# A change to a kernel

A Trainium2 kernel in raw Bass. Each change is traced through the code before it is run; then its result is given, and at the end why.

## The kernel

This version passes the check below. Parts that the changes do not touch are left out, as marked.

~~~python
from contextlib import ExitStack
import concourse.bass as bass
from concourse import mybir
ALU = mybir.AluOpType
ACT = mybir.ActivationFunctionType
AX = mybir.AxisListType
F32 = mybir.dt.float32
I32 = mybir.dt.int32
F32R = mybir.dt.float32r
T = 128
D = 256
DC = D // 128
# ... lines 13 to 36 left out
        self.used = self.banks = self.used_fast = 0
# ... lines 38 to 40 left out
        for sem in Stage.resting:
# ... lines 42 to 46 left out
    def sb(self, name, shape, dt=F32):
        n = 1
        for d in shape[1:]:
            n *= d
        if dt == F32R:
            assert self.used_fast + n <= self.fast, f"{self.name}: no room for {name}"
            v = self.fast_arena[0:shape[0], self.used_fast:self.used_fast + n]
            self.used_fast += n
        else:
            assert self.used + n <= self.arena_size, f"{self.name}: no room for {name}"
            v = self.arena[0:shape[0], self.used:self.used + n]
            self.used += n
            if dt != F32:
                v = v.bitcast(dt)
        names = "abcd"[:len(shape) - 1]
        if len(names) > 1:
            v = v.rearrange(f"p ({' '.join(names)}) -> p {' '.join(names)}", **dict(zip(names, shape[1:])))
        return v
    def ps(self, name, banks=1):
        at = self.banks
        self.banks += banks
        assert self.banks <= 8, f"{self.name}: no bank for {name}"
        return self.psum[:, at, :] if banks == 1 else self.psum[:, at:at + banks, :]
    def sem(self, name):
        if name not in self.sems:
            self.sems[name] = self.nc.alloc_semaphore(f"{self.name}_{name}")
        return self.sems[name]
# ... lines 74 to 85 left out
def linker(eng, sem, base=0):
    count = [0]
    def link(ins):
        count[0] += 1
        ins.then_inc(sem, 1)
        eng.wait_ge(sem, base + count[0])
    link.count = count
    return link
def dve_moments(dve, link, src, st, mv, eps, done, again=None):
# ... lines 95 to 113 left out
    link(dve.scalar_tensor_tensor(out=r, in0=half, scalar=1.5, in1=r, op0=ALU.add, op1=ALU.mult))
    dve.tensor_scalar(dst, src, mv[:, 0:1], r, ALU.subtract, ALU.mult).then_inc(done, 1)
    dve.wait_ge(done, 1)
class NormX:
    def __init__(self, s, x, ident, ps):
        self.s, self.x, self.ident, self.ps = s, x, ident, ps
        self.st, self.mv = s.sb("x_st", [128, 6]), s.sb("x_mv", [128, 4])
        self.xn, self.xnT = s.sb("xn", [128, D]), s.sb("xnT", [128, DC, T])
    def dve(self, dve, link):
        s = self.s
        dve_moments(dve, link, self.x[:, :], self.st[:, :], self.mv, 1e-5, s.sem("x_var"))
        dve_rescale(dve, link, self.xn[:, :], self.x[:, :], self.mv, s.sem("x_var"), s.sem("x_std"), s.sem("xn"))
        dve.wait_ge(s.sem("xnT_ps"), 1)
        dve.tensor_copy(self.xnT[:, :, :], self.ps[:, 0:D].rearrange("p (c t) -> p c t", c=DC)).then_inc(s.sem("xnT"), 1)
    def act(self, act):
        s = self.s
        act.wait_ge(s.sem("x_var"), 1)
        act.activation(self.mv[:, 2:3], self.mv[:, 1:2], ACT.Sqrt).then_inc(s.sem("x_std"), 1)
    def pe(self, pe):
        s = self.s
        pe.wait_ge(s.sem("xn"), 1)
        for c in range(DC):
            mm = pe.transpose(self.ps[:, c * 128:(c + 1) * 128], self.xn[:, c * 128:(c + 1) * 128], self.ident[:, :])
        mm.then_inc(s.sem("xnT_ps"), 1)
def cols(ps, c=DC):
    return ps[:, 0:c * 128].rearrange("p (c t) -> p c t", c=c)
def finish(eng, ins, sem, n=1):
    ins.then_inc(sem, 1)
    eng.wait_ge(sem, n)
def pe_transposes(pe, ps, src, ident, n=DC):
    for c in range(n):
        mm = pe.transpose(ps[:, c * 128:(c + 1) * 128], src[:, c * 128:(c + 1) * 128], ident[:, :])
    return mm
def pe_dense(pe, out, lhsT, rhs, n=DC):
    for c in range(n):
        mm = pe.matmul(out, lhsT(c), rhs(c), start=(c == 0), stop=(c == n - 1))
    return mm
# ... lines 151 to 156 left out
        self.A = A
        s.hand_on(A, "raw_in", "mean_in", "rstd_in", "wq_in", "wk_in", "wv_in")
    def sp(self, sp):
        A = self.A
        raw, mean, rstd, weights = first_parts(A)
        sp.dma_start(raw, A["ctxT"][:, :, 0:CH]).then_inc(A["sems"]["raw_in"], 16)
        for name, dst in (("mean", mean), ("rstd", rstd)):
            sp.dma_start(dst, A["ctx_" + name][0:CH].partition_broadcast(128)).then_inc(A["sems"][name + "_in"], 16)
        for name, dst in zip(("wq", "wk", "wv"), weights):
            sp.dma_start(dst, A["L1_xattn_" + name]).then_inc(A["sems"][name + "_in"], 16)
class ProjectedAttention:
    HD = 64
    RING = 8
    def __init__(self, s, H, A, prefix, ident, scale, keysT_dram, mask_dram=None, tail=None, parts_dram=None, side=None,
                 norm_dram=None, decay=None):
        self.s, self.H, self.A, self.prefix, self.ident, self.scale = s, H, A, prefix, ident, scale
        self.keysT_dram, self.mask_dram, self.tail, self.parts_dram = keysT_dram, mask_dram, tail, parts_dram
        self.side, self.norm_dram, self.decay = side, norm_dram, decay
        self.P, self.E = H // 2, H * self.HD
        self.N = NCH + (1 if tail is not None else 0)
        self.M = self.P * self.N
        E, P = self.E, self.P
# ... lines 179 to 199 left out
        self.outT, self.acc = s.sb("outT", [128, T]), s.sb("acc", [128, H, self.HD])
# ... lines 201 to 236 left out
        self.slot = {use: i % 2 for i, use in enumerate(uses)}
        self.before = {use: uses[i - 2] for i, use in enumerate(uses) if i >= 2}
# ... lines 239 to 261 left out
        for name, dst in (("wk", self.wk_raw), ("wq", self.wq_raw)):
            sp.dma_start(dst, self.A[self.prefix + name]).then_inc(self.s.sem(name + "_in"), 16)
# ... lines 264 to 293 left out
        for name, dst, src in (("mean", self.mean, self.norm_dram[0]), ("rstd", self.rstd, self.norm_dram[1])):
            sp.dma_start(dst[:, :], src[n * CH:(n + 1) * CH].partition_broadcast(128)).then_inc(self.s.sem(name + "_in"), 16)
# ... lines 296 to 303 left out
    def pe_queries(self, pe, nxT, nxT_sem, count=1):
# ... lines 305 to 329 left out
        ps = self.pe_slot(pe, "k", m, i)
# ... lines 331 to 334 left out
        lo, width = self.halves(n)[i]
# ... lines 336 to 349 left out
        ps = self.pe_slot(pe, *use)
# ... lines 351 to 367 left out
        for i, (lo, width) in enumerate(self.halves(n)):
# ... lines 369 to 418 left out
        pe.transpose(self.ps_o, self.outT[:, :], self.ident[:, :]).then_inc(s.sem("turn"), 1)
# ... lines 420 to 456 left out
        lo, width = self.halves(m // self.P)[i]
# ... lines 458 to 462 left out
        ps = self.ps_kv[self.slot[use]]
# ... lines 464 to 501 left out
        act.wait_ge(s.sem(name + "_in"), 16)
# ... lines 503 to 568 left out
        lo, width = self.halves(m // self.P)[i]
# ... lines 570 to 613 left out
        dve.wait_ge(s.sem("turn"), m + 1)
# ... lines 615 to 620 left out
                                     op0=ALU.mult, op1=ALU.add).then_inc(s.sem("acc"), 1)
# ... lines 622 to 650 left out
        dve.wait_ge(s.sem("acc"), 2 * self.M)
# ... lines 652 to 736 left out
        mm.then_inc(s.sem("out_ps"), 1)
# ... lines 738 to 746 left out
        self.s, self.A = s, A
# ... lines 748 to 756 left out
        self.total, self.beta = s.sb("side_total", [128, 2, 130]), s.sb("side_beta", [128, D])
# ... lines 758 to 771 left out
        s, A = self.s, self.A
        for dst, src in ((self.g, "L2_xattn_ln_gamma"), (self.b, "L2_xattn_ln_beta")):
# ... lines 774 to 829 left out
        link = linker(dve, s.sem("side_steps"), 14 * n)
# ... lines 831 to 846 left out
        link = linker(dve, s.sem("row_steps"))
# ... lines 848 to 922 left out
        self.s, self.A = s, A
# ... lines 924 to 975 left out
    for name, dst, src in rows:
        sp.dma_start(dst[:, :], A[src].partition_broadcast(128)).then_inc(s.sem(name + "_in"), 16)
# ... lines 978 to 981 left out
                       pattern=[[-1, 128]], channel_multiplier=1).then_inc(s.sem("ident"), 1)
    pool.wait_ge(s.sem("ident"), 1)
    hm = A["head_mask"]
    pool.memset(hm[:, :], 1.0).then_inc(s.sem("ones"), 1)
    pool.wait_ge(s.sem("ones"), 1)
# ... lines 987 to 996 left out
                       pattern=[[1, 128]], channel_multiplier=-1).then_inc(s.sem("causal"), 1)
    pool.iota(A["iota16"][:, :], [[1, 16]], base=0, channel_multiplier=0,
              allow_small_or_imprecise_dtypes=True).then_inc(s.sem("iota16"), 1)
    pool.memset(A["ones"][:, :], 1.0).then_inc(s.sem("ones3"), 1)
    pool.wait_ge(s.sem("causal"), 1)
    pool.wait_ge(s.sem("iota16"), 1)
    pool.wait_ge(s.sem("ones3"), 1)
def stage_l0_xattn(nc, A, x, ident):
    H = 16
# ... lines 1006 to 1013 left out
        nx, ny = NormX(s, x, ident, ps_a), RowNorm(s, "y", 1e-5)
# ... lines 1015 to 1031 left out
            pe.wait_ge(s.sem("ident"), 1)
            nx.pe(pe)
            pa.pe_queries(pe, nx.xnT, s.sem("xnT"))
# ... lines 1035 to 1066 left out
            dve.wait_ge(s.sem("out_ps"), 1)
# ... lines 1068 to 1075 left out
def stage_l1_xattn(nc, A, x, ident):
    H = 8
# ... lines 1078 to 1128 left out
            dve.wait_ge(s.sem("out_ps"), 1)
# ... lines 1130 to 1139 left out
        first = FirstExperts(s, A, "L2_ffn_", expert_buffers(A["ahead"]))
        wq, wd, g, b, bd, _, _ = small_weights(A)
# ... lines 1142 to 1147 left out
        nx, nq, ny = NormX(s, x, ident, ps_a), RowNorm(s, "nq", 1e-6), RowNorm(s, "ny", 1e-6)
# ... lines 1149 to 1162 left out
            pe.wait_ge(s.sem("xnT"), 1)
# ... lines 1164 to 1195 left out
                dve.wait_ge(s.sem(name + "_in"), 16)
# ... lines 1197 to 1218 left out
    sizes, places, at = (DC * D, DC * D, D, D, D, 3 * DC * D, DC * D), [], 0
# ... lines 1220 to 1222 left out
    wq, wd, g, b, bd, qkv, out = places
# ... lines 1224 to 1226 left out
        self.A = A
        s.hand_on(A, "wq_in", "wd_in", "g_in", "b_in", "bd_in", "w_qkv_in", "w_out_in")
    def sp(self, sp):
        A = self.A
        wq, wd, g, b, bd, qkv, out = small_weights(A)
        for name, dst, src in (("wq_in", wq, "L2_xattn_wq"), ("wd_in", wd, "L2_xattn_dense_w")):
            sp.dma_start(dst, A[src]).then_inc(A["sems"][name], 16)
        for name, dst, src in (("g_in", g, "L2_xattn_ln_gamma"), ("b_in", b, "L2_xattn_ln_beta"), ("bd_in", bd, "L2_xattn_dense_b")):
            sp.dma_start(dst, A[src].partition_broadcast(128)).then_inc(A["sems"][name], 16)
        for name, dst, src in (("w_qkv_in", qkv, "L2_attn_W_qkv"), ("w_out_in", out, "L2_attn_W_o")):
# ... lines 1237 to 1239 left out
        self.s, self.A = s, A
# ... lines 1241 to 1257 left out
def stage_l3_xattn(nc, A, x, ident):
    H, P, SEG, NS = 16, 8, 14, 7
    R = 8
    SEGS = [(0, 0, 2), (0, 2, 6), (0, 6, NCH)] + [(g, 0, NCH) for g in range(1, P)]
    size = [(c1 - c0) * CT // 2 for _, c0, c1 in SEGS]
    first = [sum(size[:i]) for i in range(len(SEGS) + 1)]
# ... lines 1264 to 1285 left out
        xn = flat("xn", D)
# ... lines 1287 to 1294 left out
        outT, acc = s.sb("outT", [128, T]), s.sb("acc", [128, H, 32])
# ... lines 1296 to 1395 left out
            def turn(i):
                b = slot["turn", i]
                wait_slot(pe, ("turn", i))
                pe.wait_ge(s.sem("outT"), i + 1)
                pe.transpose(ps_t[b][:, 0:T], outT[:, :], ident[:, :]).then_inc(s.sem("out_ps"), 1)
# ... lines 1401 to 1517 left out
            def turn(i):
                g, b, done = SEGS[i][0], slot["turn", i], sum(accs[:i])
                dve.wait_ge(s.sem("out_ps"), i + 1)
                mine = acc[:, 2 * g:2 * g + 2, :]
                parts = ps_t[b][:, 0:T].rearrange("p (h a e) -> p h a e", h=2, a=2)
                if accs[i] == 3:
                    dve.wait_ge(s.sem("alpha"), i)
                    dve.wait_ge(s.sem("acc"), done)
                    for a in range(2):
                        dve.scalar_tensor_tensor(out=acc[:, 2 * g + a, :], in0=acc[:, 2 * g + a, :], scalar=alpha[:, i - 1, a:a + 1],
                                                 in1=parts[:, 0, a, :], op0=ALU.mult, op1=ALU.add).then_inc(s.sem("acc"), 1)
                else:
                    dve.tensor_copy(mine, parts[:, 0, :, :]).then_inc(s.sem("acc"), 1)
                dve.wait_ge(s.sem("acc"), done + accs[i] - 1)
                dve.tensor_tensor(mine, mine, parts[:, 1, :, :], ALU.add).then_inc(s.sem("acc"), 1)
            def out(i):
                dve.wait_ge(s.sem("values"), first[i + 1])
                wait(dve, "out_ps", i)
                dve.tensor_copy(outT[:, :], ps_o[:, 0:T]).then_inc(s.sem("outT"), 1)
# ... lines 1537 to 1598 left out
class SmallHeads:
    H, HD = 16, 16
# ... lines 1601 to 1869 left out
def stage_l3_ffn(nc, A, x, ident):
    REG = 5
# ... lines 1872 to 2080 left out
class SlottedExperts:
    E, F, ROWS = 8, 1024, 32
# ... lines 2083 to 2103 left out
    def blocks(self, g):
        return range(4 * g, min(4 * g + 4, self.B))
# ... lines 2106 to 2133 left out
        def expert(b):
            return slice(b, b + 1) if b < self.E else bass.ds(spilled[b - self.E], 1)
# ... lines 2136 to 2145 left out
    def pool(self, pool):
        pool.iota(self.iota[:, :], [[1, self.B * self.ROWS]], base=1, channel_multiplier=0,
                  allow_small_or_imprecise_dtypes=True).then_inc(self.s.sem("slots"), 1)
# ... lines 2149 to 2166 left out
    def pe_turned(self, pe, g):
        s, R = self.s, self.rows(g)
# ... lines 2169 to 2189 left out
    def pe_back(self, pe):
        s = self.s
        pe.wait_ge(s.sem("gated"), 1)
        for g in range(self.G):
            R = self.rows(g)
            mm = pe.transpose(self.ps_k[0:R, g * T:(g + 1) * T], self.gated[:, g * T:g * T + R], self.ident[:, :])
        mm.then_inc(s.sem("back_ps"), 1)
    def pe_out(self, pe):
        s = self.s
        pe.wait_ge(s.sem("back"), self.G)
        for g in range(self.G):
            R = self.rows(g)
# ... lines 2202 to 2208 left out
    def act_group(self, act, g):
        s, R = self.s, self.rows(g)
# ... lines 2211 to 2216 left out
    def act_back(self, act):
        s = self.s
        act.wait_ge(s.sem("back_ps"), 1)
        for g in range(self.G):
            R = self.rows(g)
# ... lines 2222 to 2226 left out
    def dve_hidden(self, dve, g):
        s, R = self.s, self.rows(g)
# ... lines 2229 to 2235 left out
    def dve_down(self, dve, g):
        s, R = self.s, self.rows(g)
# ... lines 2238 to 2248 left out
def stage_l1_ffn(nc, A, x, ident):
    E, SPILL = 8, 3
    with Stage(nc, "l1f", held=HELD + SMALL) as s:
# ... lines 2252 to 2256 left out
        wr, br = s.sb("wr", [128, DC]), s.sb("br", [128, 1])
        key, fl, g8, q8, ab = (s.sb(n, [128, 1]) for n in ("key", "fl", "g8", "q8", "ab"))
        whole = s.sb("whole", [128, 1], I32)
        oh, mine, pl = s.sb("oh", [128, E]), s.sb("mine", [128, E]), s.sb("pl", [128, 1])
        fl32, z, slot = s.sb("fl32", [128, 1]), s.sb("z", [128, 1]), s.sb("slot", [128, 2])
        extra = s.sb("extra", [128, 4, 2 * E])
        over, past, tb = s.sb("over", [128, E]), s.sb("past", [128, SPILL, E]), s.sb("tb", [128, 1])
        count = s.sb("count", [128, SPILL])
        block = s.block()
        S = ex.static()
# ... lines 2267 to 2309 left out
        def _(dve):
# ... lines 2311 to 2336 left out
            upto = extra[:, 3, E:2 * E]
# ... lines 2338 to 2355 left out
def stage_l2_ffn(nc, A, x, ident):
    E = 8
    with Stage(nc, "l2f", held=HELD) as s:
# ... lines 2359 to 2364 left out
        sc, s2, oh = s.sb("sc", [128, E]), s.sb("s2", [128, E]), s.sb("oh", [128, 2, E])
        m, r = s.sb("m", [128, 2]), s.sb("r", [128, 4])
        ok, at, base, slot = s.sb("ok", [128, 2, E]), s.sb("at", [128, 2, E]), s.sb("base", [128, E]), s.sb("slot", [128, 2])
        other = s.sb("other", [128, E * ex.ROWS])
        block = s.block()
        S = ex.static()
# ... lines 2371 to 2375 left out
        def _(pe):
# ... lines 2377 to 2382 left out
            pe.matmul(ps_a[:, E:2 * E], A["ones"][:, :], oh[:, 0, :], start=False, stop=True,
                      skip_group_check=True).then_inc(s.sem("place_ps"), 1)
# ... lines 2385 to 2396 left out
        def _(act):
            nx.act(act)
            act.wait_ge(s.sem("shifted"), 1)
            act.activation(sc[:, :], sc[:, :], ACT.Exp, accum_out=r[:, 0:1]).then_inc(s.sem("exp"), 1)
# ... lines 2401 to 2408 left out
        def _(dve):
# ... lines 2410 to 2413 left out
            dve.tensor_scalar(sc[:, :], ps_k[:, 0:E], r[:, 1:2], None, ALU.subtract).then_inc(s.sem("shifted"), 1)
# ... lines 2415 to 2421 left out
            dve.sem_inc(s.sem("chosen"), 1)
# ... lines 2423 to 2425 left out
            dve.wait_ge(s.sem("place_ps"), 1)
            place = ps_a[:, 0:2 * E].rearrange("p (k e) -> p k e", k=2)
# ... lines 2428 to 2431 left out
            dve.wait_ge(s.sem("slots"), 1)
            link(dve.tensor_scalar(other[:, :], ex.iota[:, :], slot[:, 0:1], None, ALU.is_equal))
            finish(dve, dve.scalar_tensor_tensor(out=ex.disp[:, :], in0=ex.iota[:, :], scalar=slot[:, 1:2], in1=other[:, :],
                                                 op0=ALU.is_equal, op1=ALU.add), s.sem("disp"))
            link(dve.tensor_scalar(other[:, :], other[:, :], m[:, 0:1], None, ALU.mult))
            ex.dve_gathered(dve, 0, S, "xg")
            link(dve.tensor_scalar(ex.gated[:, :], ex.iota[:, :], slot[:, 1:2], m[:, 1:2], ALU.is_equal, ALU.mult))
            finish(dve, dve.tensor_tensor(ex.gated[:, :], ex.gated[:, :], other[:, :], ALU.add), s.sem("gated"))
            for g in range(2):
                ex.dve_hidden(dve, g)
                ex.dve_down(dve, g)
            ex.dve_out(dve, link)
def stage_l0_ffn(nc, A, x, ident):
    E, F = 16, 512
    FC = F // 128
    TWO_PI = 6.283185307179586
# ... lines 2448 to 2541 stand in the diff
                if n >= 2:
                    act.wait_ge(s.sem("y"), (n - 2) * 2 + 2)
                for j in range(2):
                    act.wait_ge(s.sem("freq_ps"), n * 2 + j + 1)
                    act.activation(pos[:, n % 2, j, :], ps_f[j][:, :], ACT.Relu).then_inc(s.sem("pos"), 1)
                for j in range(2):
                    act.wait_ge(s.sem("negabs"), n * 2 + j + 1)
                    act.activation(sp_[:, n % 2, j, :], sp_[:, n % 2, j, :], ACT.Exp).then_inc(s.sem("exp"), 1)
                if n >= 3:
                    act.wait_ge(s.sem("hid"), (n - 3) * 2 + 2)
                for j in range(2):
                    act.wait_ge(s.sem("mag_ps"), n * 2 + j + 1)
                    act.activation(mag[:, n % 3, j, :], ps_m[j][:, :], ACT.Tanh).then_inc(s.sem("tanh"), 1)
# ... lines 2555 to 2563 stand in the diff
                for j in range(2):
                    act.wait_ge(s.sem("angle"), n * 2 + j + 1)
                    act.activation(arg[:, j, :], arg[:, j, :], ACT.Sin, bias=quarter[:, 0:1]).then_inc(s.sem("cos"), 1)
                if n + 2 < PAIRS:
                    soft(n + 2)
            act.wait_ge(s.sem("ms"), 1)
            act.activation(r[:, 1:2], r[:, 2:3], ACT.Sqrt).then_inc(s.sem("rms"), 1)
        @block.vector
        def _(dve):
            def fold(n):
                k = n % 2
                for j in range(2):
                    dve.wait_ge(s.sem("pos"), n * 2 + j + 1)
                    dve.scalar_tensor_tensor(out=sp_[:, k, j, :], in0=pos[:, k, j, :], scalar=-2.0,
                                             in1=ps_f[j][:, :], op0=ALU.mult, op1=ALU.add).then_inc(s.sem("negabs"), 1)
            def turned(n):
                k = n % 2
                dve.wait_ge(s.sem("log"), n + 1)
# ... lines 2582 to 2660 stand in the diff
            dve.wait_ge(s.sem("rms"), 1)
            dve_rsqrt(dve, link, r[:, 0:1], r[:, 1:2], r[:, 2:3])
            dve.wait_ge(s.sem("nw_in"), 16)
            link(dve.scalar_tensor_tensor(out=acc[:, :], in0=acc[:, :], scalar=r[:, 0:1], in1=nw[:, :],
                                          op0=ALU.mult, op1=ALU.mult))
            link(dve.tensor_tensor(x[:, :], x[:, :], acc[:, :], ALU.add))
def stage_l1_attn(nc, A, x, ident):
    H, HD, I = 8, 64, 512
    IC = I // 128
# ... lines 2670 to 2672 left out
    with Stage(nc, "mls", held=AHEAD + BUFFER) as s:
        first = FirstExperts(s, A, "L1_ffn_", expert_buffers(A["ahead"]) + expert_buffers(A["experts0"]))
# ... lines 2675 to 2683 left out
        xa, xaT, base = s.sb("xa", [128, D]), s.sb("xaT", [128, DC, T]), s.sb("base", [128, D])
# ... lines 2685 to 2697 left out
        den, hh, sq, hn = s.sb("den", [128, H]), s.sb("hh", [128, I]), s.sb("sq", [128, I]), s.sb("hn", [128, I])
# ... lines 2699 to 2703 left out
        def _(sp):
            def row(n, done):
                sp.dma_start(rows[n][:, :], A[PFX + n].partition_broadcast(128)).then_inc(s.sem(done), 16)
# ... lines 2707 to 2716 left out
            for n in ("q", "k", "o"):
                sp.dma_start(wts[n][:, :, :], A[PFX + "W_" + n]).then_inc(s.sem(f"w_{n}_in"), 16)
# ... lines 2719 to 2736 left out
        def _(pe):
# ... lines 2738 to 2779 left out
            for c in range(IC):
                for odd in range(2):
                    lo = HD * odd
# ... lines 2783 to 2837 left out
        def _(dve):
# ... lines 2839 to 2865 left out
            for m in range(1, K):
                ins = dve.scalar_tensor_tensor(out=xh[:, :], in0=xt[:, m:m + I], scalar=rows["conv_w"][:, m:m + 1],
# ... lines 2868 to 2898 left out
            for c in range(IC):
                ins = dve.tensor_scalar(qT[:, c, :], P[0][:, c * T:(c + 1) * T], bqk[:, 0, c:c + 1], None, ALU.add)
            ins.then_inc(s.sem("qT"), 1)
            dve.wait_ge(s.sem("k_ps"), 1)
            for c in range(IC):
                ins = dve.tensor_scalar(kT[:, c, :], P[1][:, c * T:(c + 1) * T], bqk[:, 1, c:c + 1], HD ** -0.5,
# ... lines 2905 to 2926 left out
            for g in range(2):
# ... lines 2928 to 2939 left out
                finish(dve, dve.tensor_tensor(h3, h3, add_cols(hmu[:, gs], HD), ALU.subtract), s.sem("centered"), g + 1)
            for g in range(2):
                gs, half = slice(4 * g, 4 * g + 4), slice(256 * g, 256 * g + 256)
                dve.wait_ge(s.sem("sq"), g + 1)
# ... lines 2944 to 2956 left out
def more_layouts(i, out):
# ... lines 2958 to 2987 left out
    out["L3_ffn_W_kqv"] = chunked(np.concatenate([w[:, D:2 * D], w[:, :D], w[:, 2 * D:]], 1))
    out["L3_ffn_guide"] = i["L3_ffn_g_info"][0, 0]
    out["L3_ffn_W_proj"] = chunked(i["L3_ffn_W_proj"])
    out["L3_ffn_b_proj"] = i["L3_ffn_b_proj"]
    for p, w1, b1, w2, b2 in (("L1_ffn_", i["L1_ffn_W1"], i["L1_ffn_b1"], i["L1_ffn_W2"], i["L1_ffn_b2"]),
                              ("L2_ffn_", i["L2_ffn_fc1_w"].transpose(0, 2, 1), i["L2_ffn_fc1_b"][:, 0],
                               i["L2_ffn_fc2_w"], i["L2_ffn_fc2_b"][:, 0])):
        out[p + "W1"] = np.stack([chunked(w) for w in w1])
        out[p + "W2"] = np.stack([chunked(w) for w in w2])
        out[p + "b1"] = b1
        out[p + "b2"] = b2
    out["L1_ffn_wr"] = i["L1_ffn_wr"].reshape(DC, 128).T
# ... lines 3000 to 3006 stand in the diff
        out["L0_ffn_bank_" + n] = np.stack([chunked(w) for w in i["L0_ffn_bank_" + n]])
    p = "L1_attn_"
    out[p + "W_up"] = chunked(np.concatenate([i[p + "W_up_l"].T, i[p + "W_up_r"].T], 1))
    for n in ("skip", "q", "k", "v", "o", "down"):
        out[p + "W_" + n] = chunked(i[p + "W_" + n].T)
    out[p + "W_if"] = chunked(np.concatenate([i[p + "W_i"].T, i[p + "W_f"].T], 1))
    for n in ("b_up_l", "b_up_r", "b_skip", "b_v", "b_o", "mh_g", "mh_b", "b_down", "conv_w", "conv_b"):
        out[p + n] = i[p + n].reshape(-1)
    out[p + "ln_cols"] = np.stack([i[p + "ln_g"].reshape(DC, 128).T, i[p + "ln_b"].reshape(DC, 128).T], 1)
    out[p + "b_qk"] = np.stack([i[p + "b_q"].reshape(-1, 128).T, i[p + "b_k"].reshape(-1, 128).T], 1)
    out[p + "b_if"] = np.stack([i[p + "b_i"], i[p + "b_f"]], 1)
def stage_store(nc, A, x, ident):
    with Stage(nc, "store") as s:
# ... lines 3020 to 3026 left out
def program(nc, A, stages):
    Stage.resting = []
    with ExitStack() as ctx:
# ... lines 3030 to 3032 left out
        A["causal"] = ctx.enter_context(nc.sbuf_tensor("causal", [128, 128], F32))
        A["iota16"] = ctx.enter_context(nc.sbuf_tensor("iota16", [128, 16], F32))
        A["ones"] = ctx.enter_context(nc.sbuf_tensor("ones", [128, 128], F32))
# ... lines 3036 to 3043 left out
        for stage in [*stages, stage_store]:
            if stage is stage_l0_ffn:
                A["soon"], A["sems"] = soon.enter_context(nc.sbuf_tensor("soon", [128, SOON], F32)), {}
            if stage is stage_l1_attn:
                soon.close()
                ahead_at = -(-nc.sbuf_base // 32) * 32
                A["ahead"], A["sems"] = held.enter_context(nc.sbuf_tensor("ahead", [128, AHEAD], F32)), {}
                experts_at = -(-nc.sbuf_base // 32) * 32
                A["experts0"] = held.enter_context(nc.sbuf_tensor("experts0", [128, BUFFER], F32))
# ... lines 3053 to 3098 left out
~~~

## The check

Each version is built for the chip and then run in the instruction-level simulator with its race detector on. The run must end, and the outputs must be finite and agree with the reference within bounds. A version can fail by a data race, a semaphore race, a deadlock, NaN or inf, wrong values, a read of memory that it has not written, or a refusal by the build. The simulator fills memory that was never written with NaN and refuses most reads of bytes that still belong to an earlier tile.

## Change 1, to the kernel above

~~~diff
--- before.py
+++ after.py
@@ -2448,94 +2448,163 @@
     C1 = 6.28125
     C2 = TWO_PI - C1
     LOW, HIGH = -4.712387, 1.570796
-    PAIRS = E // 2
+    ROWS, SPILL, RING = 64, 3, 6
+    B, S = E + SPILL, E * ROWS
+    G = -(-B // 2)
+    PAIRS, ALL = G // 2, B * ROWS
+    PIECES = [(0, 512), (512, S), (S, ALL)]
     with Stage(nc, "l0f", held=SOON) as s:
         soon = FirstParts(s, A)
-        wm, wf = s.sb("wm", [128, 2, 2, DC, F]), s.sb("wf", [128, 2, 2, DC, F])
-        wd = s.sb("wd", [128, 2, 2, FC, D])
-        ph = s.sb("ph", [128, E, FC])
+        wm, wf = s.sb("wm", [128, RING, DC, F]), s.sb("wf", [128, RING, DC, F])
+        wd = s.sb("wd", [128, RING, FC, D])
+        ph = s.sb("ph", [128, RING // 2, F])
         wr, br = s.sb("wr", [128, DC, E]), s.sb("br", [128, E])
         nw = s.sb("nw", [128, D])
-        sc, oh = s.sb("sc", [128, E]), s.sb("oh", [128, 2, E])
-        m, r, gate = s.sb("m", [128, 2]), s.sb("r", [128, 4]), s.sb("gate", [128, E])
+        sc, oh, both = s.sb("sc", [128, E]), s.sb("oh", [128, 2, E]), s.sb("both", [128, E])
+        m, r = s.sb("m", [128, 2]), s.sb("r", [128, 4])
+        ok, at = s.sb("ok", [128, 2, E]), s.sb("at", [128, 2, E])
+        base, slot = s.sb("base", [128, E]), s.sb("slot", [128, 2, 2])
+        extra, past = s.sb("extra", [128, 5, 2 * E]), s.sb("past", [128, SPILL, E])
+        count, spilled = s.sb("count", [128, SPILL]), s.sb("spilled", [128, SPILL], I32)
+        front = s.sb("front", [128, S + 3 * ALL])
+        iota, first, disp, gated = (front[:, 0:S], front[:, S:S + ALL], front[:, S + ALL:S + 2 * ALL], front[:, S + 2 * ALL:S + 3 * ALL])
+        y = front[:, 0:G * D].rearrange("p (g d) -> p g d", g=G)
+        hidT = front[:, G * D:G * D + 2 * F].rearrange("p (j f t) -> p j f t", j=2, f=FC)
+        xg, back = s.sb("xg", [128, DC, ALL]), s.sb("back", [128, G, T])
         sp_, pos, mag = s.sb("sp", [128, 2, 2, F]), s.sb("pos", [128, 2, 2, F]), s.sb("mag", [128, 3, 2, F])
-        turns, arg = s.sb("turns", [128, 2, F]), s.sb("arg", [128, 2, F])
+        arg = s.sb("arg", [128, 2, F])
         whole = s.sb("whole", [128, 2, F], I32)
         quarter = s.sb("quarter", [128, 1])
-        hid = s.sb("hid", [128, 2, 2, FC, T])
+        hid = s.sb("hid", [128, 2, 2, F])
         acc, sq = s.sb("acc", [128, D]), s.sb("sq", [128, D])
-        ps_m, ps_f = [s.ps(f"ps_m{j}") for j in range(2)], [s.ps(f"ps_f{j}") for j in range(2)]
-        ps_t, ps_y = s.ps("ps_t"), [s.ps(f"ps_y{j}") for j in range(2)]
-        nx = NormX(s, x, ident, ps_t)
+        ps_m, ps_f, ps_t, ps_y = ([s.ps(f"ps_{k}{j}") for j in range(2)] for k in "mfty")
+        ps_x = [ps_m, ps_f, ps_t]
+        ps_out = ps_f[0][:, 0:D]
+        nx = NormX(s, x, ident, ps_t[0])
         block = s.block()
+        def blocks(g):
+            return range(2 * g, min(2 * g + 2, B))
+        def used(b):
+            return (b - RING) // 2 + 1
         @block.sync
         def _(sp):
             load_rows(sp, s, A, [("br", br, "L0_ffn_router_bias")])
             sp.dma_start(wr[:, :, :], A["L0_ffn_router_w"]).then_inc(s.sem("wr_in"), 16)
-            for n in range(PAIRS):
-                b = n % 2
-                for name, dst, used in (("freq", wf, "freq_ps"), ("mag", wm, "mag_ps")):
-                    for j in range(2):
-                        if n >= 2:
-                            sp.wait_ge(s.sem(used), (n - 2) * 2 + j + 1)
-                        sp.dma_start(dst[:, b, j, :, :], A["L0_ffn_bank_" + name][2 * n + j:2 * n + j + 1, :, :, :]).then_inc(
-                            s.sem(f"{name}_in{b}{j}"), 16)
-                if n == 0:
-                    sp.dma_start(ph[:, :, :], A["L0_ffn_bank_phase"]).then_inc(s.sem("phase_in"), 16)
+            more = []
+            def expert(b):
+                return slice(b, b + 1) if b < E else bass.ds(more[b - E], 1)
+            def phase(b):
+                if b >= RING:
+                    sp.wait_ge(s.sem("y"), used(b))
+                sp.dma_start(ph[ROWS * (b % 2):ROWS * (b % 2 + 1), b // 2 % (RING // 2), :],
+                             A["L0_ffn_bank_phase"][expert(b), :].to_broadcast([ROWS, F])).then_inc(s.sem(f"phase_in{b % RING}"), 16)
+            for b in range(B):
+                if b == E:
+                    sp.wait_ge(s.sem("spilled"), 1)
+                    more += [sp.value_load(spilled[0:1, j:j + 1], min_val=0, max_val=E - 1) for j in range(SPILL)]
+                for name, dst, done in (("freq", wf, "freq_ps"), ("mag", wm, "mag_ps")):
+                    if b >= RING:
+                        sp.wait_ge(s.sem(done), used(b))
+                    sp.dma_start(dst[:, b % RING, :, :], A["L0_ffn_bank_" + name][expert(b), :, :, :]).then_inc(s.sem(f"{name}_in{b % RING}"), 16)
+                if b >= 4:
+                    phase(b - 4)
+            for b in range(B - 4, B):
+                phase(b)
             load_rows(sp, s, A, [("nw", nw, "L0_ffn_norm_w")])
             soon.sp(sp)
         @block.gpsimd
         def _(pool):
-            for n in range(PAIRS):
-                b = n % 2
-                for j in range(2):
-                    e = 2 * n + j
-                    if n >= 2:
-                        pool.wait_ge(s.sem("expert_ps"), (n - 2) * 2 + j + 1)
-                    pool.dma_start(wd[:, b, j, :, :], A["L0_ffn_bank_down"][e:e + 1, :, :, :]).then_inc(
-                        s.sem(f"down_in{b}{j}"), 16)
+            pool.iota(iota, [[1, S]], base=1, channel_multiplier=0, allow_small_or_imprecise_dtypes=True).then_inc(s.sem("slots"), 1)
+            for b in range(B):
+                if b == E:
+                    pool.wait_ge(s.sem("spilled"), 1)
+                    more = [pool.value_load(spilled[0:1, j:j + 1], min_val=0, max_val=E - 1) for j in range(SPILL)]
+                e = slice(b, b + 1) if b < E else bass.ds(more[b - E], 1)
+                if b >= RING:
+                    pool.wait_ge(s.sem("expert_ps"), used(b))
+                pool.dma_start(wd[:, b % RING, :, :], A["L0_ffn_bank_down"][e, :, :, :]).then_inc(s.sem(f"down_in{b % RING}"), 16)
         @block.tensor
         def _(pe):
             nx.pe(pe)
             pe.wait_ge(s.sem("wr_in"), 16)
             pe.wait_ge(s.sem("xnT"), 1)
             pe_dense(pe, ps_y[0][:, 0:E], lambda c: nx.xnT[:, c, :], lambda c: wr[:, c, :]).then_inc(s.sem("router_ps"), 1)
+            pe.wait_ge(s.sem("chosen"), 1)
+            pe.matmul(ps_y[1][:, 0:E], A["causal"][:, :], both[:, :], start=True, stop=True)
+            pe.matmul(ps_y[1][:, E:2 * E], A["ones"][:, :], both[:, :], start=True, stop=True).then_inc(s.sem("place_ps"), 1)
+            for i, (lo, hi) in enumerate(PIECES):
+                pe.wait_ge(s.sem("disp"), i + 1)
+                for c in range(DC):
+                    pe.matmul(ps_x[i][c][:, 0:hi - lo], nx.xn[:, c * 128:(c + 1) * 128], disp[:, lo:hi],
+                              start=True, stop=True).then_inc(s.sem(f"xg_ps{c}"), 1)
             def up(n):
-                b = n % 2
+                for name, ps, w, free in (("freq", ps_f, wf, "negabs"), ("mag", ps_m, wm, "tanh")):
+                    for j in range(2):
+                        g = 2 * n + j
+                        if n >= 1:
+                            pe.wait_ge(s.sem(free), (n - 1) * 2 + j + 1)
+                        for c in range(DC):
+                            for b in blocks(g):
+                                if c == 0:
+                                    pe.wait_ge(s.sem(f"{name}_in{b % RING}"), b // RING * 16 + 16)
+                                k = ROWS * (b % 2)
+                                mm = pe.matmul(ps[j][k:k + ROWS, :], xg[:, c, b * ROWS:(b + 1) * ROWS], w[:, b % RING, c, :],
+                                               start=(c == 0), stop=(c == DC - 1))
+                        mm.then_inc(s.sem(name + "_ps"), 1)
+            def turn(n):
                 for j in range(2):
-                    pe.wait_ge(s.sem(f"freq_in{b}{j}"), n // 2 * 16 + 16)
+                    pe.wait_ge(s.sem("hid"), n * 2 + j + 1)
                     if n >= 1:
-                        pe.wait_ge(s.sem("negabs"), (n - 1) * 2 + j + 1)
+                        pe.wait_ge(s.sem("hidT"), (n - 1) * 2 + j + 1)
                     for f in range(FC):
-                        mm = pe_dense(pe, ps_f[j][:, f * T:(f + 1) * T], lambda c: wf[:, b, j, c, f * 128:(f + 1) * 128],
-                                      lambda c: nx.xnT[:, c, :])
-                    mm.then_inc(s.sem("freq_ps"), 1)
+                        mm = pe.transpose(ps_t[j][:, f * T:(f + 1) * T], hid[:, n % 2, j, f * 128:(f + 1) * 128], ident[:, :])
+                    mm.then_inc(s.sem("hidT_ps"), 1)
+            def down(n):
                 for j in range(2):
-                    pe.wait_ge(s.sem(f"mag_in{b}{j}"), n // 2 * 16 + 16)
+                    g = 2 * n + j
+                    pe.wait_ge(s.sem("hidT"), g + 1)
                     if n >= 1:
-                        pe.wait_ge(s.sem("tanh"), (n - 1) * 2 + j + 1)
+                        pe.wait_ge(s.sem("y_in"), (n - 1) * 2 + j + 1)
                     for f in range(FC):
-                        mm = pe_dense(pe, ps_m[j][:, f * T:(f + 1) * T], lambda c: wm[:, b, j, c, f * 128:(f + 1) * 128],
-                                      lambda c: nx.xnT[:, c, :])
-                    mm.then_inc(s.sem("mag_ps"), 1)
-            def down(n):
-                b = n % 2
-                for j in range(2):
-                    pe.wait_ge(s.sem(f"down_in{b}{j}"), n // 2 * 16 + 16)
-                    if n >= 1:
-                        pe.wait_ge(s.sem("acc"), (n - 1) * 2 + j + 1)
-                    else:
-                        pe.wait_ge(s.sem("router"), 1)
-                    pe.wait_ge(s.sem("hid"), n * 2 + j + 1)
-                    pe_dense(pe, ps_y[j][:, 0:D], lambda c: hid[:, b, j, c, :], lambda c: wd[:, b, j, c, :], FC).then_inc(s.sem("expert_ps"), 1)
+                        for b in blocks(g):
+                            if f == 0:
+                                pe.wait_ge(s.sem(f"down_in{b % RING}"), b // RING * 16 + 16)
+                            k = ROWS * (b % 2)
+                            mm = pe.matmul(ps_y[j][k:k + ROWS, 0:D], hidT[:, j, f, k:k + ROWS], wd[:, b % RING, f, :],
+                                           start=(f == 0), stop=(f == FC - 1))
+                    mm.then_inc(s.sem("expert_ps"), 1)
+            def out(n):
+                for g in (2 * n, 2 * n + 1):
+                    R = ROWS * len(blocks(g))
+                    pe.wait_ge(s.sem("y_in"), 2 * n + 2)
+                    mm = pe.matmul(ps_out, back[0:R, g, :], y[0:R, g, :], start=(g == 0), stop=(g == G - 1))
+                if n == PAIRS - 1:
+                    mm.then_inc(s.sem("out_ps"), 1)
+            for c in range(DC):
+                pe.wait_ge(s.sem(f"xg{c}"), 2)
             up(0)
+            for c in range(DC):
+                pe.wait_ge(s.sem(f"xg{c}"), 3)
+            pe.wait_ge(s.sem("gated"), 1)
+            for g in range(G):
+                R, ps = ROWS * len(blocks(g)), (ps_t[0], ps_t[1], ps_y[1])[g // 4]
+                mm = pe.transpose(ps[0:R, g % 4 * T:(g % 4 + 1) * T], gated[:, g * T:g * T + R], ident[:, :])
+                if g % 4 == 3 or g == G - 1:
+                    mm.then_inc(s.sem("back_ps"), 1)
             up(1)
+            pe.wait_ge(s.sem("back"), 4)
             for n in range(PAIRS):
                 if n + 2 < PAIRS:
                     up(n + 2)
                 if n >= 1:
+                    turn(n - 1)
                     down(n - 1)
+            pe.wait_ge(s.sem("negabs"), G)
+            for n in range(PAIRS - 1):
+                out(n)
+            turn(PAIRS - 1)
             down(PAIRS - 1)
+            out(PAIRS - 1)
         @block.scalar
         def _(act):
             def soft(n):
@@ -2555,9 +2624,12 @@
                 act.wait_ge(s.sem("exp"), n * 2 + 2)
                 act.activation(sp_[:, n % 2, :, :], sp_[:, n % 2, :, :], ACT.Ln, bias=A["ones"][:, 0:1]).then_inc(s.sem("log"), 1)
             nx.act(act)
-            soft(0)
             act.wait_ge(s.sem("second"), 1)
             act.activation(r[:, 1:2], r[:, 0:1], ACT.Exp).then_inc(s.sem("ratio"), 1)
+            for i, (lo, hi) in enumerate(PIECES):
+                act.wait_ge(s.sem("xg_ps1"), i + 1)
+                act.activation(xg[:, 1, lo:hi], ps_x[i][1][:, 0:hi - lo], ACT.Copy).then_inc(s.sem("xg1"), 1)
+            soft(0)
             soft(1)
             act.wait_ge(s.sem("quarter"), 1)
             for n in range(PAIRS):
@@ -2582,79 +2654,128 @@
                 if n >= 1:
                     dve.wait_ge(s.sem("hid"), n * 2)
                 for j in range(2):
-                    for f in range(FC):
-                        at = slice(f * T, (f + 1) * T)
-                        ins = dve.scalar_tensor_tensor(out=arg[:, j, at], in0=sp_[:, k, j, at], scalar=ph[:, 2 * n + j, f:f + 1],
-                                                       in1=pos[:, k, j, at], op0=ALU.add, op1=ALU.add)
-                    ins.then_inc(s.sem("y"), 1)
+                    dve.scalar_tensor_tensor(out=arg[:, j, :], in0=sp_[:, k, j, :], scalar=0.1, in1=pos[:, k, j, :],
+                                             op0=ALU.add, op1=ALU.add).then_inc(s.sem("sum"), 1)
+                for j in range(2):
+                    for b in blocks(2 * n + j):
+                        dve.wait_ge(s.sem(f"phase_in{b % RING}"), b // RING * 16 + 16)
+                    dve.wait_ge(s.sem("sum"), n * 2 + j + 1)
+                    dve.tensor_tensor(arg[:, j, :], arg[:, j, :], ph[:, (2 * n + j) % (RING // 2), :], ALU.add).then_inc(s.sem("y"), 1)
                 for j in range(2):
                     dve.wait_ge(s.sem("y"), n * 2 + j + 1)
-                    dve.tensor_scalar(turns[:, j, :], arg[:, j, :], 1 / TWO_PI, 0.25, ALU.mult, ALU.add).then_inc(s.sem("turns"), 1)
-                for j in range(2):
-                    dve.wait_ge(s.sem("turns"), n * 2 + j + 1)
-                    dve.tensor_copy(whole[:, j, :], turns[:, j, :]).then_inc(s.sem("whole"), 1)
+                    dve.tensor_scalar(whole[:, j, :], arg[:, j, :], 1 / TWO_PI, 0.25, ALU.mult, ALU.add).then_inc(s.sem("whole"), 1)
                 for j in range(2):
                     dve.wait_ge(s.sem("whole"), n * 2 + j + 1)
-                    dve.tensor_copy(turns[:, j, :], whole[:, j, :]).then_inc(s.sem("k"), 1)
-                for j in range(2):
-                    dve.wait_ge(s.sem("k"), n * 2 + j + 1)
-                    dve.scalar_tensor_tensor(out=arg[:, j, :], in0=turns[:, j, :], scalar=-C1, in1=arg[:, j, :],
+                    dve.scalar_tensor_tensor(out=arg[:, j, :], in0=whole[:, j, :], scalar=-C1, in1=arg[:, j, :],
                                              op0=ALU.mult, op1=ALU.add).then_inc(s.sem("less_c1"), 1)
                 for j in range(2):
                     dve.wait_ge(s.sem("less_c1"), n * 2 + j + 1)
-                    dve.scalar_tensor_tensor(out=arg[:, j, :], in0=turns[:, j, :], scalar=-C2, in1=arg[:, j, :],
+                    dve.scalar_tensor_tensor(out=arg[:, j, :], in0=whole[:, j, :], scalar=-C2, in1=arg[:, j, :],
                                              op0=ALU.mult, op1=ALU.add).then_inc(s.sem("less_c2"), 1)
                 for j in range(2):
                     dve.wait_ge(s.sem("less_c2"), n * 2 + j + 1)
                     dve.tensor_scalar(arg[:, j, :], arg[:, j, :], HIGH, LOW, ALU.min, ALU.max).then_inc(s.sem("angle"), 1)
-            def add(n):
+            def turn(n):
                 for j in range(2):
-                    e = n * 2 + j
-                    dve.wait_ge(s.sem("expert_ps"), e + 1)
-                    if e >= 1:
-                        dve.wait_ge(s.sem("acc"), e)
-                    dve.scalar_tensor_tensor(out=acc[:, :], in0=ps_y[j][:, 0:D], scalar=gate[:, e:e + 1],
-                                             in1=acc[:, :], op0=ALU.mult, op1=ALU.add).then_inc(s.sem("acc"), 1)
+                    dve.wait_ge(s.sem("hidT_ps"), n * 2 + j + 1)
+                    if n >= 1:
+                        dve.wait_ge(s.sem("expert_ps"), (n - 1) * 2 + j + 1)
+                    dve.tensor_copy(hidT[:, j, :, :], cols(ps_t[j], FC)).then_inc(s.sem("hidT"), 1)
+            def store(n):
+                for j in range(2):
+                    g = n * 2 + j
+                    dve.wait_ge(s.sem("expert_ps"), g + 1)
+                    dve.tensor_copy(y[:, g, :], ps_y[j][:, 0:D]).then_inc(s.sem("y_in"), 1)
             link = linker(dve, s.sem("dve_steps"))
             nx.dve(dve, link)
             finish(dve, dve.memset(quarter[:, :], TWO_PI / 4), s.sem("quarter"))
-            fold(0)
+            link(dve.memset(extra[:, :, :], 0.0))
+            link(dve.tensor_scalar(base[:, :], A["iota16"][:, 0:E], float(ROWS), None, ALU.mult))
             dve.wait_ge(s.sem("br_in"), 16)
             dve.wait_ge(s.sem("router_ps"), 1)
-            finish(dve, dve.tensor_tensor(sc[:, :], ps_y[0][:, 0:E], br[:, :], ALU.add), s.sem("router"))
+            link(dve.tensor_tensor(sc[:, :], ps_y[0][:, 0:E], br[:, :], ALU.add))
             dve_first_max(dve, link, A, sc[:, :], E, m[:, 0:1], r[:, 3:4], oh[:, 0, :])
             link(dve.scalar_tensor_tensor(out=sc[:, :], in0=oh[:, 0, :], scalar=FAR, in1=sc[:, :], op0=ALU.mult, op1=ALU.add))
             dve_first_max(dve, link, A, sc[:, :], E, m[:, 1:2], r[:, 3:4], oh[:, 1, :])
+            finish(dve, dve.tensor_tensor(both[:, :], oh[:, 0, :], oh[:, 1, :], ALU.add), s.sem("chosen"))
             dve.tensor_tensor(r[:, 0:1], m[:, 1:2], m[:, 0:1], ALU.subtract).then_inc(s.sem("second"), 1)
-            link(dve.memset(acc[:, :], 0.0))
-            dve.wait_ge(s.sem("phase_in"), 16)
-            finish(dve, dve.tensor_scalar(ph[:, :, :], ph[:, :, :], 0.1, None, ALU.add), s.sem("phase"))
+            def distribute(i, place, lower):
+                here = place.unsqueeze(1).to_broadcast([128, 2, E])
+                link(dve.tensor_tensor(at[:, :, :], here, lower.unsqueeze(1).to_broadcast([128, 2, E]), ALU.add))
+                link(dve.tensor_tensor(ok[:, :, :], ok[:, :, :], oh[:, :, :], ALU.mult))
+                link(dve.tensor_tensor(at[:, :, :], at[:, :, :], ok[:, :, :], ALU.mult))
+                link(dve.tensor_reduce(slot[:, i, :], at[:, :, :], AX.X, ALU.add))
+            def dispatch(piece, i):
+                lo, hi = PIECES[piece]
+                names = iota[:, lo:hi] if i == 0 else iota[:, 0:hi - lo]
+                link(dve.tensor_scalar(first[:, lo:hi], names, slot[:, i, 0:1], None, ALU.is_equal))
+                dve.scalar_tensor_tensor(out=disp[:, lo:hi], in0=names, scalar=slot[:, i, 1:2], in1=first[:, lo:hi],
+                                         op0=ALU.is_equal, op1=ALU.add).then_inc(s.sem("disp"), 1)
+            def gathered(i):
+                lo, hi = PIECES[i]
+                dve.wait_ge(s.sem("xg_ps0"), i + 1)
+                dve.tensor_copy(xg[:, 0, lo:hi], ps_x[i][0][:, 0:hi - lo]).then_inc(s.sem("xg0"), 1)
+            dve.wait_ge(s.sem("place_ps"), 1)
+            place, total = sq[:, 0:E], ps_y[1][:, E:2 * E]
+            link(dve.tensor_copy(place, ps_y[1][:, 0:E]))
+            link(dve.tensor_scalar(ok[:, :, :], place.unsqueeze(1).to_broadcast([128, 2, E]), ROWS + 0.5, None, ALU.is_lt))
+            distribute(0, place, base[:, :])
+            dve.wait_ge(s.sem("slots"), 1)
+            dispatch(0, 0)
+            dispatch(1, 0)
+            gathered(0)
+            link(dve.tensor_scalar(extra[:, 0, E:2 * E], total, ROWS + 0.5, None, ALU.is_gt))
+            for i in range(4):
+                link(dve.tensor_tensor(extra[:, i + 1, E:2 * E], extra[:, i, E:2 * E], extra[:, i, E - 2 ** i:2 * E - 2 ** i], ALU.add))
+            upto = extra[:, 4, E:2 * E]
+            link(dve.tensor_tensor(base[:, :], upto, extra[:, 0, E:2 * E], ALU.subtract))
+            link(dve.tensor_scalar(base[:, :], base[:, :], float(ROWS), float(-ROWS), ALU.mult, ALU.add))
+            link(dve.tensor_scalar(ok[:, :, :], place.unsqueeze(1).to_broadcast([128, 2, E]), ROWS + 0.5, None, ALU.is_gt))
+            distribute(1, place, base[:, :])
+            dispatch(2, 1)
+            gathered(1)
+            dve.wait_ge(s.sem("ratio"), 1)
+            link(dve.tensor_scalar(r[:, 2:3], r[:, 1:2], 1.0, None, ALU.add))
+            link(dve.reciprocal(r[:, 2:3], r[:, 2:3]))
+            link(dve.tensor_tensor(r[:, 3:4], r[:, 1:2], r[:, 2:3], ALU.mult))
+            gathered(2)
+            for i, (lo, hi) in enumerate(((0, S), (S, ALL))):
+                names = iota[:, 0:hi - lo]
+                link(dve.tensor_scalar(gated[:, lo:hi], names, slot[:, i, 1:2], r[:, 3:4], ALU.is_equal, ALU.mult))
+            finish(dve, dve.scalar_tensor_tensor(out=gated[:, :], in0=first[:, :], scalar=r[:, 2:3], in1=gated[:, :],
+                                                 op0=ALU.mult, op1=ALU.add), s.sem("gated"))
+            link(dve.tensor_tensor(past[:, :, :], upto.unsqueeze(1).to_broadcast([128, SPILL, E]),
+                                   A["iota16"][:, 0:SPILL].unsqueeze(2).to_broadcast([128, SPILL, E]), ALU.is_le))
+            link(dve.tensor_reduce(count[:, :], past[:, :, :], AX.X, ALU.add))
+            finish(dve, dve.tensor_scalar(spilled[:, :], count[:, :], E - 1.0, None, ALU.min), s.sem("spilled"))
+            fold(0)
+            for i, ps in enumerate((ps_t[0], ps_t[1])):
+                dve.wait_ge(s.sem("back_ps"), i + 1)
+                dve.tensor_copy(back[:, 4 * i:4 * i + 4, :], cols(ps, 4)).then_inc(s.sem("back"), 1)
+            dve.wait_ge(s.sem("back_ps"), 3)
+            dve.tensor_copy(back[:, 8, :], ps_y[1][:, 0:T]).then_inc(s.sem("back"), 1)
+            dve.tensor_copy(back[0:ROWS, 9, :], ps_y[1][0:ROWS, T:2 * T]).then_inc(s.sem("back"), 1)
             fold(1)
             for n in range(PAIRS):
                 k = n % 2
                 turned(n)
-                if n == 0:
-                    dve.wait_ge(s.sem("ratio"), 1)
-                    link(dve.tensor_scalar(r[:, 2:3], r[:, 1:2], 1.0, None, ALU.add))
-                    link(dve.reciprocal(r[:, 2:3], r[:, 2:3]))
-                    link(dve.tensor_tensor(r[:, 3:4], r[:, 1:2], r[:, 2:3], ALU.mult))
-                    link(dve.tensor_scalar(gate[:, :], oh[:, 0, :], r[:, 2:3], None, ALU.mult))
-                    link(dve.scalar_tensor_tensor(out=gate[:, :], in0=oh[:, 1, :], scalar=r[:, 3:4], in1=gate[:, :],
-                                                  op0=ALU.mult, op1=ALU.add))
                 if n + 2 < PAIRS:
                     fold(n + 2)
                 if n >= 1:
-                    add(n - 1)
+                    turn(n - 1)
                 for j in range(2):
                     dve.wait_ge(s.sem("cos"), n * 2 + j + 1)
                     dve.wait_ge(s.sem("tanh"), n * 2 + j + 1)
                     if n >= 2:
-                        dve.wait_ge(s.sem("expert_ps"), (n - 2) * 2 + 2)
-                    dve.tensor_tensor(hid[:, k, j, :, :], mag[:, n % 3, j, :].rearrange("p (f t) -> p f t", f=FC),
-                                      arg[:, j, :].rearrange("p (f t) -> p f t", f=FC), ALU.mult).then_inc(s.sem("hid"), 1)
-            add(PAIRS - 1)
-            dve.wait_ge(s.sem("acc"), E)
+                        dve.wait_ge(s.sem("hidT_ps"), (n - 2) * 2 + 2)
+                    dve.tensor_tensor(hid[:, k, j, :], mag[:, n % 3, j, :], arg[:, j, :], ALU.mult).then_inc(s.sem("hid"), 1)
+                if n >= 1:
+                    store(n - 1)
+            turn(PAIRS - 1)
+            store(PAIRS - 1)
+            dve.wait_ge(s.sem("out_ps"), 1)
             link = linker(dve, s.sem("dve_end"))
+            link(dve.tensor_copy(acc[:, :], ps_out))
             link(dve.tensor_tensor(sq[:, :], acc[:, :], acc[:, :], ALU.mult))
             link(dve.tensor_reduce(r[:, 2:3], sq[:, :], AX.X, ALU.add))
             dve.tensor_scalar(r[:, 2:3], r[:, 2:3], 1 / D, 1e-6, ALU.mult, ALU.add).then_inc(s.sem("ms"), 1)
@@ -3000,7 +3121,7 @@
     out["L1_ffn_br"] = i["L1_ffn_br"].reshape(1)
     out["L2_ffn_gate_w"] = chunked(i["L2_ffn_gate_w"].T)
     out["L0_ffn_router_w"] = chunked(i["L0_ffn_router_w"].T)
-    out["L0_ffn_bank_phase"] = np.ascontiguousarray(i["L0_ffn_bank_phase"].reshape(16, 4, 128).transpose(2, 0, 1))
+    out["L0_ffn_bank_phase"] = i["L0_ffn_bank_phase"]
     for n in ("router_bias", "norm_w"):
         out["L0_ffn_" + n] = i["L0_ffn_" + n]
     for n in ("mag", "freq", "down"):
~~~

### Trace

1. The hunks, in diff order. Constants: ROWS=64, SPILL=3, RING=6, B=19, S=1024, G=10, PAIRS=5, ALL=1216, PIECES (0,512), (512,1024), (1024,1216).
 - Buffers: weights become six-slot rings, `ph` becomes [128,3,512], and `front` is shared by `iota/first/disp/gated` and later `y/hidT`. `xg`, `back`, `extra`, `past`, `spilled` are new.
 - PSUM: `ps_m, ps_f, ps_t, ps_y`, two each, with `ps_x` and `ps_out` as aliases.
 - SP and Pool: per-block loads, the last three indexed by register.
 - PE: place counts, gather, 64-row matmuls, transposes, combination.
 - ACT: copies of xg chunk 1 before `soft(0)`.
 - DVE: slot assignment, phase add, int32 `whole`, `turn`, `store`.
 - Host: the phase bank stays unreshaped.

2. Space. PSUM takes 4*2=8 banks, and `ps` allows 8. In SBUF the rings take 18432 floats, `ph` 1536, `front` 4672, xg 2432, back 1280, sp/pos/mag 7168, arg and whole 2048, hid 2048, the rest about 1700. The sum is about 41300 floats, or 161 KiB, against roughly 208 KiB usable on the Trainium skill's SBUF page. `SOON` and the resident tensors are left out, so the full total cannot be formed.

3. `front`. iota is 0:1024, first 1024:2240, disp 2240:3456, gated 3456:4672. y takes 0:2560 and hidT 2560:3584. Can hidT overwrite gated (3456:3584) before PE has read it? DVE writes hidT after `hidT_ps`, which PE raises after its gated transposes. TensorE matmuls complete in program order, so this closes. y is written after `expert_ps`, later on PE than every read of disp. DVE's reads of iota and first are linked or are followed through `disp` to PE. This closes too.

4. Slot arithmetic. `place` counts choices in `both`; `at = place + 64e`, and `ok` is place < 64.5. An accepted slot lies in 1..1024 if the count includes the token itself. iota starts at 1, so slot 0 matches nothing. How `causal` is filled is left out, but the L2 stage also matches against an iota with base=1. Overflow: 4*65=260 exceeds the 256 choices, so at most three experts spill, which is SPILL. The prefix sum uses shifts 1, 2, 4, 8 over zeroed left halves; i=3 reads 8:24, in range. The spill base is 64*exclusive-64, so places 65..128 map to 1..64 of the right block. `past` counts experts with `upto <= j`, which is the index of spilled expert j+1, capped at 15. Each step is linked.

5. Gather. PE waits `disp` 1, 2, 3 and writes ps_m, ps_f, ps_t. DVE evacuates chunk 0 and ACT chunk 1, in different banks. Does `up(0)` overwrite unread data? It waits `xg0` and `xg1` at 2, so ps_m and ps_f are free; the waits at 3 free ps_t before the gated transposes. ACT must pass `second` first, and DVE raises it before placing. DVE waits `ratio` after `dispatch(2, 1)`, and ACT's Exp precedes its copies, so there is no cycle. Every xg column 0..1215 is written.

6. Back matrix. g=0..3 go to ps_t[0], 4..7 to ps_t[1], 8 and 9 to ps_y[1]; `back_ps` reaches 3. The last has R=64, columns 1152:1216. ps_y[1] also held the counts, but `total` is read in a linked instruction before `gated`. DVE raises `back` to 4, and PE waits for 4 before the first `turn` or `down` touches ps_t or ps_y.

7. 64-row matmuls. For g=0, c=0, block 0 writes partitions 0:64 with start and block 1 writes 64:128 with start; then c=1 adds to both. Does the second start clear the first's bits? The Trainium skill's PSUM page clears per bank and 32-partition quadrant, and the quadrants are disjoint. The contraction spans all 128 rows, so no differing row tiles arise. The moving operand is 512 wide, one bank. `down` has the same form with 256 columns.

8. Weight ring. Block 6 waits `freq_ps`/`mag_ps` at (6-6)//2+1=1, the group of blocks 0 and 1. Block 10 waits 3, block 18 waits 7, the group of 12 and 13. Load semaphores are per slot and expect 16, 32, 48, 64; each new load follows PE's use, hence its wait on the earlier one. Two loads never share one semaphore in flight. `wd` follows `expert_ps` likewise. The phase slot b//2%3 with half b%2 agrees with b%6, and DVE reads (2n+j)%3.

9. Can SP stall in a circle? Phase 6 comes after the weights of block 10 and needs `y` 1. `turned(0)` needs phases 0..3, sent by block 7, and `up(1)` needs weights to block 7. Block 11 follows, and `up(2)` can finish. Block 15 comes after phase 10, which needs `y` 3. `turned(1)` needs phases 4..7 (sent by block 11) and hid(0), not `up(3)`, so block 15 arrives. Block 16 needs `spilled`, raised before `fold(0)`, `freq_ps` and `mag_ps` at 6 from `up(2)`. Block 18 needs 7 from `up(3)` and follows phase 13, which needs `y` 4. Phases 14..18 need `y` 5, 5, 6, 6, 7, met by `turned(2)` and `turned(3)`. No cycle.

10. Middle trip n=2. PE: up(4), turn(1), down(1). up(4) needs negabs(3) and tanh(3), given at DVE n=1 `fold(3)` and by ACT `soft(3)`. DVE: turned(2), fold(4), turn(1), hid(2), store(1). fold(4) needs ACT's soft(4), after Sin(2) and `up(4)`; all are available. down(1) needs `y_in` from store(0), at the end of DVE n=1. hid(2) waits `hidT_ps` 2; hidT copies wait for the previous `expert_ps`.

11. Last trip, g=9 with block 18 only. Partitions 64:128 of ps_f[1], ps_m[1] and ps_y[1] keep g=7's data, and ph's upper half in slot 0 keeps block 13. All were written and waited for, and Sin's argument is clamped. Down uses only hidT columns 0:64, and `out` uses rows 0:64 of back and y. Nothing stale enters the sum.

12. Output bank. `ps_out` is ps_f[0]. PE waits `negabs` at G=10, after DVE's last read; ACT's Relu reads precede those. out(0..3) waits `y_in` up to 8: store(3) sits at the end of DVE n=4 and needs hid(4), which needs `hidT_ps` 6, not turn(4). Then turn(4), down(4), out(4) run. Turn and down use other banks, so the open group survives. DVE copies acc after `out_ps`; the removed memset is no longer needed.

13. Sine path. arg = softplus sum + 0.1 via `sum`, then + phase via `y`. Each in-place step waits on the last. `whole` is now written directly as int32 and read as a stream; the VectorE page states that integers are converted to fp32, exact at this size. ACT reuses pos after `y`, which follows the reads. All DVE SBUF inputs start at partition 0.

14. Phase source. `[expert(b), :].to_broadcast([ROWS, F])` repeats a DRAM row, and the DMA page allows a source to repeat. For b>=16 the index is a register bounded by 0..15, loaded after `spilled`. The host array's raw shape is left out; the indexing needs [16,512].

15. Weighing. No race, cycle or unwritten read follows from the printed lines. The riskiest new access is the reuse of `front` by hidT over gated, closed by `dve.wait_ge(s.sem("hidT_ps"), n * 2 + j + 1)`. What remains is unseen space, semaphore supply and the phase array's shape. The forecast is that the version passes.

Verdict before the run: it passes the check (chance of passing: 77 in 100).

### Result

The version passed the check. It also gave the right result on a Trainium2 chip.

## Why change 1 passed

A near version deadlocked:

~~~text
DeadlockException: Deadlock detected!
simulate(): machine quiescent with 28 timeline(s) still parked — deadlock:
  core 0 I-23170: parked on SemWait { wait: SyncWait { sync_type: semaphore, id: 247, ant_name: Some("l0f_y"), wait_mode: sem_ge_imm, wait_value: Some(1), wait_reg: None }, receive_overhead_ns: 0 }
  core 0 I-23312: parked on SemWait { wait: SyncWait { sync_type: semaphore, id: 101, ant_name: Some("l0f_expert_ps"), wait_mode: sem_ge_imm, wait_value: Some(1), wait_reg: None }, receive_overhead_ns: 8 }
[cut]
~~~

From that version to this one (the hunks that bear on the fault; 3 others are left out):

~~~diff
--- before.py
+++ after.py
@@ -2491,17 +2491,24 @@
             load_rows(sp, s, A, [("br", br, "L0_ffn_router_bias")])
             sp.dma_start(wr[:, :, :], A["L0_ffn_router_w"]).then_inc(s.sem("wr_in"), 16)
+            more = []
+            def expert(b):
+                return slice(b, b + 1) if b < E else bass.ds(more[b - E], 1)
+            def phase(b):
+                if b >= RING:
+                    sp.wait_ge(s.sem("y"), used(b))
+                sp.dma_start(ph[ROWS * (b % 2):ROWS * (b % 2 + 1), b // 2 % (RING // 2), :],
+                             A["L0_ffn_bank_phase"][expert(b), :].to_broadcast([ROWS, F])).then_inc(s.sem(f"phase_in{b % RING}"), 16)
             for b in range(B):
                 if b == E:
                     sp.wait_ge(s.sem("spilled"), 1)
-                    more = [sp.value_load(spilled[0:1, j:j + 1], min_val=0, max_val=E - 1) for j in range(SPILL)]
-                e = slice(b, b + 1) if b < E else bass.ds(more[b - E], 1)
+                    more += [sp.value_load(spilled[0:1, j:j + 1], min_val=0, max_val=E - 1) for j in range(SPILL)]
                 for name, dst, done in (("freq", wf, "freq_ps"), ("mag", wm, "mag_ps")):
                     if b >= RING:
                         sp.wait_ge(s.sem(done), used(b))
-                    sp.dma_start(dst[:, b % RING, :, :], A["L0_ffn_bank_" + name][e, :, :, :]).then_inc(s.sem(f"{name}_in{b % RING}"), 16)
-                if b >= RING:
-                    sp.wait_ge(s.sem("y"), used(b))
-                sp.dma_start(ph[ROWS * (b % 2):ROWS * (b % 2 + 1), b // 2 % (RING // 2), :],
-                             A["L0_ffn_bank_phase"][e, :].to_broadcast([ROWS, F])).then_inc(s.sem(f"phase_in{b % RING}"), 16)
+                    sp.dma_start(dst[:, b % RING, :, :], A["L0_ffn_bank_" + name][expert(b), :, :, :]).then_inc(s.sem(f"{name}_in{b % RING}"), 16)
+                if b >= 4:
+                    phase(b - 4)
+            for b in range(B - 4, B):
+                phase(b)
             load_rows(sp, s, A, [("nw", nw, "L0_ffn_norm_w")])
             soon.sp(sp)
~~~

It could most easily have broken in the order of SP's loads. `up(1)` covers groups 2 and 3, so it needs the weights of blocks 4 to 7. DVE runs `fold(1)` before `turned(0)`, and `fold(1)` needs `pos` from ACT, which needs `up(1)`. The first `y` increment therefore depends on block 7's weights.

In the near version SP reached block 6, met `sp.wait_ge(s.sem("y"), used(b))` with `used(6)` = 1, and only afterwards would send block 7's weights. That closes a circle: SP, PE, ACT, DVE, SP. The message shows a wait on `l0f_y` for 1, likely this SP wait. The wait on `l0f_expert_ps` for 1 fits Pool's block 6 `wd` load, a victim, since no `down` had run. The message names neither engine, and its list is cut.

In the passing version `if b >= 4: phase(b - 4)` puts phase 6 after block 10's weights, so block 7 is already sent. Later trips hold too: phase 10, needing `y` 3, follows block 14, while `turned(1)` needs weights only through block 11, for `fold(2)`.

The deciding rule comes from the code: a blocked in-order queue cannot issue a later load on which its own wait depends.

The trace in hindsight. The forecast was right. Step 9 decided it: phases 0..3 go out by block 7, `up(1)` needs weights to block 7, and phase 6 follows block 10. Its values recount: `used(10)` = 3, `used(13)` = 4, and phases 14..18 need 5, 5, 6, 6, 7. It left unsaid that `fold(1)` stands before `turned(0)`, the link that made the near order fatal. 

Step 15 ranked the reuse of `front` as riskiest, while the near run broke in the load order. Steps 2, 4 and 14 rested partly on left-out lines: total space, the fill of `causal`, the phase array's shape. The simulator pass settles that the build fits and the shape is accepted; the correct chip result agrees.

To carry over. When small loads join a ring of prefetched weights on one in-order queue, take each new wait at its first trip and list which later loads on that queue its increment needs, including work the consumer runs first, as `fold(1)` before `turned(0)`.
